# A change to a kernel

A Trainium2 kernel in Tile for eight cores. Each change is traced through the code before it is run; then its result is given, and at the end why.

## The inputs

From the reference program:

~~~python
kernel_name = 'mk_adj_resnorm_d2_adj_r2_dfb6c8'
~~~

The reference program's inputs, by name, type and shape, before any split over the cores:

~~~text
x: bfloat16 [128, 64, 384]
adj: bfloat16 [128, 64, 64]
L0_gnn_wq: bfloat16 [384, 384]
L0_gnn_bq: bfloat16 [384]
L0_gnn_wk: bfloat16 [384, 384]
L0_gnn_bk: bfloat16 [384]
L0_gnn_wv: bfloat16 [384, 384]
L0_gnn_bv: bfloat16 [384]
L0_gnn_wo: bfloat16 [384, 384]
L0_gnn_bo: bfloat16 [384]
L0_gnn_w1: bfloat16 [384, 1536]
L0_gnn_b1: bfloat16 [1536]
L0_gnn_w2: bfloat16 [1536, 384]
L0_gnn_b2: bfloat16 [384]
L0_gnn_alpha1: bfloat16 [384]
L0_gnn_gamma1: bfloat16 [384]
L0_gnn_alpha2: bfloat16 [384]
L0_gnn_gamma2: bfloat16 [384]
L1_gnn_Wl: bfloat16 [2, 384, 384]
L1_gnn_bl: bfloat16 [2, 384]
L1_gnn_Ws: bfloat16 [2, 384, 384]
L1_gnn_bs: bfloat16 [2, 384]
L1_gnn_Wr: bfloat16 [2, 384, 384]
L1_gnn_br: bfloat16 [2, 384]
L1_gnn_ln_w: bfloat16 [2, 384]
L1_gnn_ln_b: bfloat16 [2, 384]
~~~

## The kernel

This version passes the check below.

~~~python
import concourse.tile as tile
import concourse.bass as bass
from concourse import mybir
from concourse.libnrt import PhysicalAddress, get_dma_mask_from_physical, logical_to_physical_core_id
BF = mybir.dt.bfloat16
F32 = mybir.dt.float32
ACTF = mybir.ActivationFunctionType
ALU = mybir.AluOpType
AX = mybir.AxisListType
D = 384
NP = 4
SHARD = ("core_a", "core_b", "hbm")
def input_shard_spec():
    return {"x": (SHARD, None, None), "adj": (SHARD, None, None)}
SCHED = """
q0 v q0*9 z v a0 v a1 a0 q1*4 a1 a0 q1*2 a0 q1*2 a0 q1*2 a1 a2 a1 w*2 a2 a1 a0 w*2 m
a2 a3 a2 a1 a3 w*2 a2 w*2 f0*3 a2 f0*2 a3 f0*2 a3 f0*2 a3 f0*3 y0 a3 y0 y1 f1*4 y0 y1 f1*4 y1 f1*4
w*10 g00 y2 g01 g00*2 y2 g00 g01*2 g00 y2 g01 y3 g01 g02 g00 y3 g01 g02*2 g02 y3
"""
SCHED2 = """
g02 g03 g10 g03*2 g03 g02 g10*2 g03 g10 g11 g10 g03 g11*2 g11 g12 g11 g10 g12*2 g10 g12 g13 g12 g11 g13*2 g11 g13 g12 g13 g12 g13 g13
g00 g01 g02 g03 g10 g11 g12 g13 m
"""
def bc(ap, axis, n):
    a = ap.unsqueeze(axis)
    shape = list(a.shape)
    shape[axis] = n
    return a.to_broadcast(shape)
def kernel(tc: tile.TileContext, ins: dict, outs: list) -> None:
    nc = tc.nc
    out = outs[0].rearrange("b n d -> (b n) d")
    x = ins["x"].rearrange("b n d -> (b n) d")
    adj = ins["adj"]
    V, S, G, T = nc.vector, nc.scalar, nc.gpsimd, nc.tensor
    SC_ATT = 48 ** -0.5
    SC_GNN = 384 ** -0.5
    group = [list(range(8))]
    with tc.sbuf_pool(name="cst", bufs=1) as cst, tc.sbuf_pool(name="act", bufs=1) as act, tc.sbuf_pool(
        name="wk", bufs=2
    ) as wk, tc.psum_pool(name="ps", bufs=1) as ps:
        TAGS = {"m": 3, "s": 2, "t": 1, "o": 2}
        def P1(shape, dt, nm, tag="m"):
            return ps.tile(shape, dt, tag=tag, bufs=TAGS[tag], name=nm)
        NOSYNC = mybir.DependencyInfo(mybir.DependencyClass.NoSync, mybir.DependencyReason.DATA)
        x_sb = act.tile([128, 8, D], BF, name="x_sb")
        xr = x.rearrange("(t p) d -> p t d", p=128)
        nc.sync.dma_start(out=x_sb[:, 0:2, :], in_=xr[:, 0:2, :])
        rowsA = cst.tile([8, 128], BF, name="rowsA")
        V.memset(rowsA[:], 0.0)
        for nm, dst in (("L0_gnn_bq", rowsA[0:4]), ("L0_gnn_bk", rowsA[4:8])):
            nc.sync.dma_start(out=dst.rearrange("p (h c) -> p h c", h=2)[:, :, 0:48],
                              in_=ins[nm].rearrange("(p h c) -> p h c", h=2, c=48))
        nc.sync.dma_start(out=x_sb[:, 2:4, :], in_=xr[:, 2:4, :])
        def wload(nm, src, eng, kt=3, t=None):
            if t is None:
                t = cst.tile([128, kt, src.shape[1]], BF, name=nm)
            eng.dma_start(out=t[:, :, :], in_=src.rearrange("(k p) d -> p k d", p=128))
            return t
        rows = cst.tile([28, 128], BF, name="rows")
        V.memset(rows[0:4], 0.0)
        ident = cst.tile([128, 128], BF, name="ident")
        G.memset(ident[:], 0.0)
        G.affine_select(out=ident[:], in_=ident[:], compare_op=ALU.not_equal, fill=1.0, base=0,
                        pattern=[[-1, 128]], channel_multiplier=1)
        wqk_d = wk.tile([128, 2, 3, D], BF, name="wqk_d", tag="big", bufs=2)
        wq_d = wload("wq_d", ins["L0_gnn_wq"], nc.scalar, t=wqk_d[:, 0])
        wk_d = wload("wk_d", ins["L0_gnn_wk"], nc.scalar, t=wqk_d[:, 1])
        def vrow(eng, nm, r0, n):
            src = ins[nm] if isinstance(nm, str) else nm
            eng.dma_start(out=rows[r0:r0 + n], in_=src.rearrange("(r c) -> r c", c=128))
        for eng, nm, dst in ((nc.gpsimd, "L0_gnn_bv", rows[0:4]),):
            eng.dma_start(
                out=dst.rearrange("p (h c) -> p h c", h=2)[:, :, 0:48],
                in_=ins[nm].rearrange("(p h c) -> p h c", h=2, c=48),
            )
        for nm, r0, n in (("L0_gnn_b1", 4, 12), ("L0_gnn_alpha1", 16, 3), ("L0_gnn_gamma1", 19, 3),
                          (ins["L1_gnn_ln_w"][0], 22, 3), (ins["L1_gnn_ln_b"][0], 25, 3)):
            vrow(nc.gpsimd, nm, r0, n)
        wv_d = wload("wv_d", ins["L0_gnn_wv"], nc.sync)
        adjA = cst.tile([128, NP, 2, 64], BF, name="adjA")
        adjr = adj.rearrange("(q s) i j -> s i q j", s=2)
        for s in range(2):
            nc.sync.dma_start(out=adjA[s * 64:(s + 1) * 64].rearrange("p a g j -> p (a g) j"), in_=adjr[s])
        nc.sync.dma_start(out=x_sb[:, 4:8, :], in_=xr[:, 4:8, :])
        wo_p = cst.tile([128, 4, D], BF, name="wo_p")
        V.memset(wo_p[:], 0.0)
        wor = ins["L0_gnn_wo"].rearrange("(p h c) d -> h c p d", h=2, c=48)
        for hh in range(2):
            nc.sync.dma_start(out=wo_p[hh * 64:hh * 64 + 48], in_=wor[hh])
        def brow(nm, src):
            t = cst.tile([128, D], BF, name=nm)
            nc.sync.dma_start(out=t[:], in_=(src if isinstance(src, bass.AP) else src[:]).partition_broadcast(128))
            return t
        bo_r = brow("bo_r", ins["L0_gnn_bo"])
        al1_r = brow("al1_r", ins["L0_gnn_alpha1"])
        ga1_r = brow("ga1_r", ins["L0_gnn_gamma1"])
        b2_r = brow("b2_r", ins["L0_gnn_b2"])
        ga2_r = brow("ga2_r", ins["L0_gnn_gamma2"])
        w1 = wload("w1", ins["L0_gnn_w1"], nc.sync)
        wg_all = wk.tile([128, 6, 3, D], BF, name="wg_all", tag="big2", bufs=1)
        wg_raw = []
        for l in range(2):
            for ci, c in enumerate(("Wl", "Ws", "Wr")):
                wg_raw.append(wload(f"raw{c}{l}", ins[f"L1_gnn_{c}"][l], nc.sync, t=wg_all[:, l * 3 + ci]))
        w2 = wload("w2", ins["L0_gnn_w2"], nc.sync, kt=12)
        al2_r = brow("al2_r", ins["L0_gnn_alpha2"])
        blr = cst.tile([128, 2, D], BF, name="blr")
        bs_r = cst.tile([128, 2, D], BF, name="bs_r")
        for l in range(2):
            nc.sync.dma_start(out=blr[0:64, l, :], in_=ins["L1_gnn_bl"][l].partition_broadcast(64))
            nc.sync.dma_start(out=blr[64:128, l, :], in_=ins["L1_gnn_br"][l].partition_broadcast(64))
        for l in range(2):
            nc.sync.dma_start(out=bs_r[:, l, :], in_=ins["L1_gnn_bs"][l].partition_broadcast(128))
        lnw_r = brow("lnw_r", ins["L1_gnn_ln_w"][1])
        lnb_r = brow("lnb_r", ins["L1_gnn_ln_b"][1])
        wq_p = cst.tile([128, 3, 8, 64], BF, name="wq_p")
        wk_p = cst.tile([128, 3, 8, 64], BF, name="wk_p")
        V.memset(wq_p[:, :, :, 48:64], 0.0)
        V.memset(wk_p[:, :, :, 48:64], 0.0)
        neghalf = cst.tile([128, 8], F32, name="neghalf")
        V.memset(neghalf[:], -0.5)
        vbd = [cst.tile([128, 16, 2, 64], BF, name=f"vbd{i}") for i in range(2)]
        V.memset(vbd[0][:], 0.0)
        S.copy(out=wk_p[:, :, :, 0:48], in_=wk_d.rearrange("p k (h c) -> p k h c", c=48))
        V.tensor_copy(out=wq_p[:, :, :, 0:48], in_=wq_d.rearrange("p k (h c) -> p k h c", c=48))
        pv = cst.tile([128, 36], F32, name="pv")
        bqs = cst.tile([128, 4], F32, name="bqs")
        bvT = cst.tile([128, 4], BF, name="bvT")
        c_att = cst.tile([128, D], BF, name="c_att")
        BQ, BK, B1, AL1, GA1, LW, LB = 0, 4, 12, 24, 27, 30, 33
        def vecs():
            pa_ps = P1([128, 8], BF, "pa_ps", "o")
            T.transpose(pa_ps[:], rowsA[:], ident[0:8, 0:8])
            V.tensor_copy(out=pv[:, 0:8], in_=pa_ps[:])
            V.tensor_scalar(out=bqs[:], in0=pv[:, 0:4], scalar1=SC_ATT, scalar2=None, op0=ALU.mult)
            yield
            pv_ps = P1([128, 28], BF, "pv_ps", "o")
            T.transpose(pv_ps[:], rows[:], ident[0:28, 0:28])
            V.tensor_copy(out=pv[:, 8:36], in_=pv_ps[:])
            V.tensor_copy(out=bvT[:], in_=pv[:, 8:12])
            ca_ps = P1([128, D], F32, "ca_ps", "o")
            for hp in range(4):
                T.matmul(ca_ps[:], lhsT=bvT[:, hp:hp + 1].to_broadcast([128, 128]), rhs=wo_p[:, hp, :],
                         start=hp == 0, stop=hp == 3)
            V.tensor_tensor(out=c_att[:], in0=ca_ps[:], in1=bo_r[:], op=ALU.add)
            yield
        gb_r = cst.tile([128, D], BF, name="gb_r")
        G.tensor_tensor(out=gb_r[:], in0=ga1_r[:], in1=b2_r[:], op=ALU.add)
        def pow_rstd(v, n, nm):
            r = wk.tile([128, n], F32, name=nm + "r")
            G.tensor_tensor(out=r[:], in0=v[:], in1=neghalf[:, 0:n], op=ALU.pow)
            return r
        def rstd_of(var_ap, n, mulc, eps, nm):
            v = wk.tile([128, n], F32, name=nm + "v")
            V.tensor_scalar(out=v[:], in0=var_ap, scalar1=mulc, scalar2=eps, op0=ALU.mult, op1=ALU.add)
            return pow_rstd(v, n, nm)
        x1T = [act.tile([128, 3, 512], BF, name=f"x1T{c}") for c in range(2)]
        x1b = act.tile([128, 8, D], BF, name="x1b")
        st8 = {}
        warm = P1([128, 128], F32, "warm", "o")
        for i in range(26):
            T.matmul(warm[:], lhsT=ident[:], rhs=ident[:], start=True, stop=True)
        xTs, QKs = {}, {}
        def qkv(c):
            xT = wk.tile([128, 3, 512], BF, name="xT", bufs=2)
            xTs[c] = xT
            for p in range(2):
                xp = P1([128, 3, 256], BF, "xT_ps")
                for g in range(2):
                    for k in range(3):
                        T.transpose(xp[:, k, g * 128:(g + 1) * 128], x_sb[:, c * 4 + p * 2 + g, k * 128:(k + 1) * 128], ident[:])
                V.tensor_copy(out=xT[:, :, p * 256:(p + 1) * 256], in_=xp[:])
                yield
            QK = wk.tile([128, 2, 4, 512], BF, name="QK", tag="big", bufs=2)
            QKs[c] = QK
            QT, KT = QK[:, 0], QK[:, 1]
            for m in range(4):
                for (W, O, eng) in ((wq_p, QT, 0), (wk_p, KT, 1)):
                    qp = P1([128, 512], F32, "qk_ps")
                    for k in range(3):
                        T.matmul(qp[:], lhsT=W[:, k, 2 * m:2 * m + 2, :].rearrange("p h c -> p (h c)"), rhs=xT[:, k, :],
                                 start=k == 0, stop=k == 2)
                    if eng == 0:
                        S.activation(out=O[:, m, :], in_=qp[:], func=ACTF.Identity, bias=bqs[:, m:m + 1], scale=SC_ATT)
                    elif m % 2:
                        V.tensor_scalar(out=O[:, m, :], in0=qp[:], scalar1=pv[:, BK + m:BK + m + 1], scalar2=None, op0=ALU.add)
                    else:
                        S.activation(out=O[:, m, :], in_=qp[:], func=ACTF.Identity, bias=pv[:, BK + m:BK + m + 1])
                    yield
        def late():
            V.memset(vbd[1][:], 0.0)
            yield
        def attn(pr):
            c, pp = pr // 2, pr % 2
            t0 = pp * 256
            vb = vbd[pr % 2]
            for g in range(2):
                vp = P1([128, 384], F32, "v_ps")
                for s in range(2):
                    tk = t0 + g * 128 + s * 64
                    for k in range(3):
                        for hh in range(2):
                            T.matmul(
                                vp[hh * 64:(hh + 1) * 64, s * 192:(s + 1) * 192],
                                lhsT=xTs[c][:, k, tk:tk + 64],
                                rhs=wv_d[:, k, :].rearrange("p (a h c) -> p a h c", h=2, c=48)[:, :, hh, :],
                                start=k == 0, stop=k == 2)
                for hh in range(2):
                    S.copy(out=vb[hh * 64:(hh + 1) * 64, g * 8:(g + 1) * 8, hh, 0:48],
                           in_=vp[hh * 64:(hh + 1) * 64].rearrange("p (a c) -> p a c", c=48))
            sp = [P1([128, 8, 64], F32, f"s_ps{hh}", "s") for hh in range(2)]
            for g in range(2):
                for hp in range(4):
                    for s in range(2):
                        tk = t0 + g * 128 + s * 64
                        for hh in range(2):
                            T.matmul(
                                sp[hh][s * 64:(s + 1) * 64, g * 4 + hp, :],
                                lhsT=QKs[c][:, 0][hh * 64:hh * 64 + 48, hp, tk:tk + 64],
                                rhs=QKs[c][:, 1][hh * 64:hh * 64 + 48, hp, tk:tk + 64],
                                start=g == 0 and hp == 0, stop=False, skip_group_check=True)
            for hh in range(2):
                T.matmul(sp[hh][:].rearrange("p (g h) j -> p g h j", g=2), lhsT=ident[:], rhs=bc(adjA[:, pr], 2, 4),
                         start=False, stop=True, skip_group_check=True)
            mx = wk.tile([128, 2, 8], BF, name="mx")
            ee = wk.tile([128, 8, 2, 64], BF, name="ee")
            su = wk.tile([128, 16], F32, name="su")
            for hh in range(2):
                V.tensor_reduce(out=mx[:, hh, :], in_=sp[hh][:], axis=AX.X, op=ALU.max, negate=True)
            yield
            for hh in range(2):
                T.matmul(sp[hh][:], lhsT=ident[:], rhs=bc(mx[:, hh, :], 2, 64), start=False, stop=True, skip_group_check=True)
                st8["exp"] = S.activation(out=ee[:, :, hh, :], in_=sp[hh][:], func=ACTF.Exp)
            V.tensor_reduce(out=su[:], in_=ee[:].rearrange("p a h j -> p (a h) j"), axis=AX.X, op=ALU.add)
            rc = wk.tile([128, 16], BF, name="rc")
            with nc.allow_low_precision("bf16 softmax weights"):
                V.reciprocal(out=rc[:], in_=su[:])
            Pm = wk.tile([128, 16, 64], BF, name="Pm")
            eef = ee[:].rearrange("p a h j -> p (a h) j")
            V.tensor_tensor(out=Pm[:, 0:10], in0=eef[:, 0:10], in1=bc(rc[:, 0:10], 2, 64), op=ALU.mult)
            G.tensor_tensor(out=Pm[:, 10:16], in0=eef[:, 10:16], in1=bc(rc[:, 10:16], 2, 64), op=ALU.mult)
            yield
            ptp = P1([128, 8, 128], BF, "pt_ps", "t")
            for a in range(8):
                T.transpose(ptp[:, a, :], Pm[:, 2 * a:2 * a + 2].rearrange("p h j -> p (h j)"), ident[:])
            PT = wk.tile([128, 8, 128], BF, name="PT")
            V.tensor_copy(out=PT[:], in_=ptp[:])
            yield
            ssq = wk.tile([128, 2], F32, name="ssq")
            cTs = []
            r1s = []
            for g in range(2):
                t = pr * 2 + g
                cp = P1([128, 4, 128], F32, "c_ps", "o")
                for hp in range(4):
                    for s in range(2):
                        T.matmul(cp[:, hp, s * 64:(s + 1) * 64], lhsT=vb[:, g * 8 + s * 4 + hp].rearrange("p h c -> p (h c)"),
                                 rhs=PT[:, g * 4 + hp, s * 64:(s + 1) * 64], start=True, stop=True)
                cT = wk.tile([128, 4, 128], BF, name="cT", bufs=4)
                S.copy(out=cT[:], in_=cp[:])
                cTs.append(cT)
            yield
            for g in range(2):
                t = pr * 2 + g
                cT = cTs[g]
                xc = wk.tile([128, D], BF, name="xc", tag="p384", bufs=8)
                G.tensor_tensor(out=xc[:], in0=x_sb[:, t], in1=c_att[:], op=ALU.add)
                op_ = P1([128, D], F32, "o_ps", "o")
                for hp in range(4):
                    T.matmul(op_[:], lhsT=cT[:, hp, :], rhs=wo_p[:, hp, :], start=hp == 0, stop=hp == 3)
                r1 = wk.tile([128, D], BF, name="r1", tag="v384", bufs=14)
                V.tensor_tensor(out=r1[:], in0=op_[:], in1=xc[:], op=ALU.add)
                jk = wk.tile([128, D], BF, name="jk", tag="jk", bufs=1)
                S.activation(out=jk[:], in_=r1[:], func=ACTF.Square, accum_out=ssq[:, g:g + 1])
                r1s.append(r1)
            rs = rstd_of(ssq[:], 2, 1.0 / D, 1e-6, "rs1")
            xns = []
            for g in range(2):
                xn = wk.tile([128, D], BF, name="xn", tag="v384", bufs=14)
                V.tensor_scalar(out=xn[:], in0=r1s[g][:], scalar1=rs[:, g:g + 1], scalar2=None, op0=ALU.mult)
                xns.append(xn)
            yield
            xnp = P1([128, 3, 256], BF, "xn_ps", "t")
            for g in range(2):
                t = pr * 2 + g
                xn = xns[g]
                for k in range(3):
                    T.transpose(xnp[:, k, g * 128:(g + 1) * 128], xn[:, k * 128:(k + 1) * 128], ident[:])
                xa = wk.tile([128, D], BF, name="xa", tag="p384", bufs=8)
                G.tensor_tensor(out=xa[:], in0=xn[:], in1=al1_r[:], op=ALU.mult)
                G.tensor_tensor(out=x1b[:, t], in0=xa[:], in1=gb_r[:], op=ALU.add)
                G.tensor_tensor(out=x_sb[:, t], in0=x_sb[:, t], in1=ga2_r[:], op=ALU.add)
            for k in range(3):
                V.tensor_scalar(out=x1T[c][:, k, t0:t0 + 256], in0=xnp[:, k, :], scalar1=pv[:, AL1 + k:AL1 + k + 1],
                                scalar2=pv[:, GA1 + k:GA1 + k + 1], op0=ALU.mult, op1=ALU.add)
        def masks():
            m2 = cst.tile([128, 64], BF, name="m2")
            m3 = cst.tile([128, 64], BF, name="m3")
            id64 = cst.tile([128, 64], BF, name="id64")
            G.memset(m2[:], 1.0)
            G.memset(m3[:], 1.0)
            G.affine_select(out=m2[:], in_=m2[:], compare_op=ALU.is_gt, fill=0.0, base=0, pattern=[[-1, 64]], channel_multiplier=1)
            G.affine_select(out=m3[:], in_=m3[:], compare_op=ALU.is_gt, fill=0.0, base=64, pattern=[[1, 64]], channel_multiplier=-1)
            V.tensor_copy(out=m2[64:128], in_=m3[64:128])
            V.tensor_copy(out=id64[0:64], in_=ident[0:64, 0:64])
            V.tensor_copy(out=id64[64:128], in_=ident[64:128, 64:128])
            adjUL = cst.tile([128, NP * 2 * 2, 64], BF, name="adjUL")
            adjD = cst.tile([128, NP * 2, 64], BF, name="adjD")
            aT_ps = P1([128, NP, 2, 128], BF, "aT_ps")
            for p in range(NP):
                for g in range(2):
                    for c in range(2):
                        T.transpose(aT_ps[c * 64:(c + 1) * 64, p, g, :], adjA[:, p, g, :], ident[:])
            V.tensor_tensor(out=adjUL[:], in0=aT_ps[:].rearrange("p a g (s i) -> p (a g s) i", s=2), in1=bc(m2[:], 1, 16), op=ALU.mult)
            G.tensor_tensor(out=adjD[:], in0=adjA[:].rearrange("p a g j -> p (a g) j"), in1=bc(id64[:], 1, 8), op=ALU.mult)
            mk.update(adjUL=adjUL, adjD=adjD)
            yield
        mk = {}
        wT = [cst.tile([128, 3, D], BF, name=f"wT{i}") for i in range(6)]
        def gw():
            for i in range(6):
                for k in range(3):
                    wp = P1([128, 3, 128], BF, "w_ps")
                    for o in range(3):
                        T.transpose(wp[:, o, :], wg_raw[i][:, o, k * 128:(k + 1) * 128], ident[:])
                    (S.copy if k == 0 else V.tensor_copy)(out=wT[i][:, k, :], in_=wp[:].rearrange("p a b -> p (a b)"))
                    yield
        h0 = act.tile([128, 8, D], BF, name="h0")
        hT = [[wk.tile([128, 3, 256], BF, name=f"hT{l}_{p}", tag="hT", bufs=8) for p in range(NP)] for l in range(2)]
        fTs = {}
        def ff1(c):
            fT = wk.tile([128, 12, 512], BF, name="fT", tag="big", bufs=2)
            fTs[c] = fT
            for m in range(12):
                fp = P1([128, 512], F32, "f_ps")
                for k in range(3):
                    T.matmul(fp[:], lhsT=w1[:, k, m * 128:(m + 1) * 128], rhs=x1T[c][:, k, :], start=k == 0, stop=k == 2)
                st8["silu"] = S.activation(out=fT[:, m, :], in_=fp[:], func=ACTF.Silu, bias=pv[:, B1 + m:B1 + m + 1])
                tc.add_manual_dep(st8["silu"].ins, st8["exp"].ins.name, NOSYNC, reason="act table order")
                yield
        def ff2(pr):
            fT = fTs[pr // 2]
            ssq2 = wk.tile([128, 2], F32, name="ssq2")
            r2s = []
            for g in range(2):
                t = pr * 2 + g
                tk = (pr % 2) * 256 + g * 128
                f2 = P1([128, D], F32, "f2_ps", "o")
                for m in range(12):
                    T.matmul(f2[:], lhsT=fT[:, m, tk:tk + 128], rhs=w2[:, m, :], start=m == 0, stop=m == 11)
                r2 = wk.tile([128, D], BF, name="r2", tag="v384", bufs=14)
                V.tensor_tensor(out=r2[:], in0=f2[:], in1=x1b[:, t], op=ALU.add)
                jk = wk.tile([128, D], BF, name="jk2", tag="jk", bufs=1)
                S.activation(out=jk[:], in_=r2[:], func=ACTF.Square, accum_out=ssq2[:, g:g + 1])
                r2s.append(r2)
                if g == 0:
                    yield
            rs = rstd_of(ssq2[:], 2, 1.0 / D, 1e-6, "rs2")
            mv = wk.tile([128, 2, 2], F32, name="mv")
            ys = []
            for g in range(2):
                t = pr * 2 + g
                y = wk.tile([128, D], BF, name="y", tag="v384", bufs=14)
                V.scalar_tensor_tensor(out=y[:], in0=r2s[g][:], scalar=rs[:, g:g + 1], in1=al2_r[:], op0=ALU.mult, op1=ALU.mult)
                y2 = wk.tile([128, D], BF, name="y2", tag="v384", bufs=14)
                V.tensor_tensor(out=y2[:], in0=y[:], in1=x_sb[:, t], op=ALU.add)
                st = wk.tile([128, 6], F32, name="st", bufs=4)
                V.bn_stats(out=st[:], in_=y2[:])
                V.bn_aggr(out=mv[:, g, :], in_=st[:])
                ys.append(y2)
            rl = rstd_of(mv[:, :, 1], 2, 1.0, 1e-5, "rl")
            for g in range(2):
                t = pr * 2 + g
                V.tensor_scalar(out=h0[:, t], in0=ys[g][:], scalar1=mv[:, g, 0:1], scalar2=rl[:, g:g + 1],
                                op0=ALU.subtract, op1=ALU.mult)
            yield
            hp_ = P1([128, 3, 256], BF, "h_ps", "t")
            for g in range(2):
                t = pr * 2 + g
                for k in range(3):
                    T.transpose(hp_[:, k, g * 128:(g + 1) * 128], h0[:, t, k * 128:(k + 1) * 128], ident[:])
            V.tensor_copy(out=hT[0][pr][:], in_=hp_[:])
        outr = out.rearrange("(r t p) d -> t p r d", r=8, p=128)
        coll, falls = {}, []
        def gather(pr, fin, g0, g1):
            cc, recv = coll["cc"], coll["cc"].sems[pr + g0]
            cols = slice(g0 * D, g1 * D)
            fall = falls[pr]
            for arm in tc.SwitchCoreId([mybir.EngineType.Pool, mybir.EngineType.SP], n=128):
                r = arm.logical % 8
                if r:
                    dst = logical_to_physical_core_id(arm.logical - r)
                    cc.remote_dma(fall[:, r - 1, cols], fin[:].rearrange("p g d -> p (g d)")[:, cols], remote_sem=recv,
                                  pid=PhysicalAddress.from_phys(dst, node_id=arm.pa.node_id).pnc, routing_id=arm.pa.rid,
                                  dma_engine_mask=get_dma_mask_from_physical(arm.pa.phys, dst))
                else:
                    if pr == 0:
                        cc.wait_entry_barrier(synchronizes=[])
                    n = sum(get_dma_mask_from_physical(logical_to_physical_core_id(arm.logical + q), arm.pa.phys).bit_count()
                            for q in range(1, 8))
                    cc.wait_inc(recv, n, acquire=[fall[:, :, cols]])
                    for g in range(g0, g1):
                        nc.sync.dma_start(out=outr[pr * 2 + g][:, 0], in_=fin[:, g])
                    for g in range(g0, g1):
                        nc.sync.dma_start(out=outr[pr * 2 + g][:, 1:8], in_=fall[:, :, g * D:(g + 1) * D])
        def gnn(l, pr):
            Wl, Ws, Wr = wT[l * 3:(l + 1) * 3]
            h = hT[l][pr]
            up = P1([128, 2, 64], F32, "u_ps", "s")
            for k in range(3):
                for g in range(2):
                    for s in range(2):
                        tk = g * 128 + s * 64
                        T.matmul(up[s * 64:(s + 1) * 64, g, :], lhsT=h[:, k, tk:tk + 64], rhs=h[:, k, tk:tk + 64],
                                 start=k == 0 and g == 0, stop=k == 2, skip_group_check=True)
            nm = wk.tile([128, 2], F32, name="nm")
            V.tensor_reduce(out=nm[:], in_=up[:], axis=AX.X, op=ALU.max)
            nms = wk.tile([128, 2], F32, name="nms")
            V.tensor_scalar(out=nms[:], in0=nm[:], scalar1=-SC_GNN, scalar2=None, op0=ALU.mult)
            e = wk.tile([128, 2, 64], BF, name="e")
            z = wk.tile([128, 2], F32, name="z")
            for g in range(2):
                ei = S.activation(out=e[:, g, :], in_=up[:, g, :], func=ACTF.Exp, bias=nms[:, g:g + 1], scale=SC_GNN,
                                  accum_out=z[:, g:g + 1])
                tc.add_manual_dep(ei.ins, st8["silu"].ins.name, NOSYNC, reason="act table order")
            yield
            hlrs = []
            for g in range(2):
                tk = g * 128
                hlr = wk.tile([128, 2, D], BF, name="hlr", bufs=5)
                hlrs.append(hlr)
                for s in range(2):
                    lr = P1([128, D], F32, "lr_ps")
                    for k in range(3):
                        for ci, W in enumerate((Wl, Wr)):
                            T.matmul(lr[ci * 64:(ci + 1) * 64, :], lhsT=h[:, k, tk + s * 64:tk + s * 64 + 64], rhs=W[:, k, :],
                                     start=k == 0, stop=k == 2)
                    V.tensor_tensor(out=hlr[:, s, :], in0=lr[:], in1=blr[:, l, :], op=ALU.add)
                yield
            ep = P1([128, 2, 128], BF, "e_ps", "s")
            for g in range(2):
                for c in range(2):
                    T.transpose(ep[c * 64:(c + 1) * 64, g, :], e[:, g, :], ident[:])
            UL = wk.tile([128, 2, 128], BF, name="UL")
            V.tensor_tensor(out=UL[:], in0=ep[:],
                            in1=mk["adjUL"][:, pr * 4:pr * 4 + 4, :].rearrange("p (g s) i -> p g (s i)", g=2), op=ALU.mult)
            dl = wk.tile([128, 64], BF, name="dl", bufs=1)
            sd = wk.tile([128, 2], F32, name="sd")
            dg = wk.tile([128, 2], F32, name="dg")
            for g in range(2):
                V.scalar_tensor_tensor(out=dl[:], in0=e[:, g, :], scalar=1.0, in1=mk["adjD"][:, pr * 2 + g, :],
                                       op0=ALU.mult, op1=ALU.mult, accum_out=dg[:, g:g + 1])
            for g in range(2):
                V.scalar_tensor_tensor(out=dl[:], in0=e[:, g, :], scalar=1.0, in1=adjA[:, pr, g, :],
                                       op0=ALU.mult, op1=ALU.mult, accum_out=sd[:, g:g + 1])
            den = wk.tile([128, 2], F32, name="den")
            V.scalar_tensor_tensor(out=den[:], in0=z[:], scalar=1e-10, in1=sd[:], op0=ALU.mult, op1=ALU.add)
            den2 = wk.tile([128, 2], F32, name="den2")
            V.tensor_tensor(out=den2[:], in0=den[:], in1=den[:], op=ALU.mult)
            yield
            mv = wk.tile([128, 2, 2], F32, name="mvg")
            cs, rls = [], []
            last = l == 1 and pr == NP - 1
            for g in range(2):
                tk = g * 128
                hlr = hlrs[g]
                hs_ps = P1([128, D], F32, "hs_ps")
                T.matmul(hs_ps[:], lhsT=ident[:], rhs=bs_r[:, l, :], start=True, stop=False)
                for k in range(3):
                    T.matmul(hs_ps[:], lhsT=h[:, k, tk:tk + 128], rhs=Ws[:, k, :], start=False, stop=k == 2)
                hsd = wk.tile([128, D], BF, name="hsd", bufs=4)
                S.activation(out=hsd[:], in_=hs_ps[:], func=ACTF.Identity, scale=dg[:, g:g + 1])
                cx = P1([128, D], F32, "cx_ps", "o")
                T.matmul(cx[:], lhsT=ident[:], rhs=hsd[:], start=True, stop=False, skip_group_check=True)
                for s in range(2):
                    T.matmul(cx[s * 64:(s + 1) * 64, :], lhsT=UL[:, g, s * 64:(s + 1) * 64], rhs=hlr[:, s, :],
                             start=False, stop=True, skip_group_check=True)
                st = wk.tile([128, 6], F32, name="stg", bufs=4)
                V.bn_stats(out=st[:], in_=cx[:])
                V.bn_aggr(out=mv[:, g, :], in_=st[:])
                cs.append(cx)
                if last:
                    vv = wk.tile([128, 1], F32, name="vv1")
                    V.scalar_tensor_tensor(out=vv[:], in0=den2[:, g:g + 1], scalar=1e-12, in1=mv[:, g, 1:2], op0=ALU.mult, op1=ALU.add)
                    rls.append(pow_rstd(vv, 1, "rl1"))
            if last:
                yield
                fin = wk.tile([128, 2, D], BF, name="fin", bufs=2)
                for g in range(2):
                    t = pr * 2 + g
                    t1 = wk.tile([128, D], BF, name="t1", tag="p384", bufs=8)
                    V.scalar_tensor_tensor(out=t1[:], in0=cs[g][:], scalar=mv[:, g, 0:1], in1=lnw_r[:], op0=ALU.subtract, op1=ALU.mult)
                    t2 = wk.tile([128, D], BF, name="t2", tag="p384", bufs=8)
                    V.scalar_tensor_tensor(out=t2[:], in0=t1[:], scalar=rls[g][:], in1=lnb_r[:], op0=ALU.mult, op1=ALU.add)
                    y = wk.tile([128, D], BF, name="yf", tag="v384", bufs=14)
                    V.scalar_tensor_tensor(out=y[:], in0=t2[:], scalar=0.0, in1=h0[:, t], op0=ALU.max, op1=ALU.add)
                    st = wk.tile([128, 6], F32, name="stf", bufs=4)
                    V.bn_stats(out=st[:], in_=y[:])
                    mf = wk.tile([128, 2], F32, name="mf1")
                    V.bn_aggr(out=mf[:], in_=st[:])
                    rf = rstd_of(mf[:, 1:2], 1, 1.0, 1e-5, "rf1")
                    V.tensor_scalar(out=fin[:, g], in0=y[:], scalar1=mf[:, 0:1], scalar2=rf[:], op0=ALU.subtract, op1=ALU.mult)
                yield
                for g in range(2):
                    gather(pr, fin, g, g + 1)
                return
            vv = wk.tile([128, 2], F32, name="vv")
            V.scalar_tensor_tensor(out=vv[:], in0=den2[:], scalar=1e-12, in1=mv[:, :, 1], op0=ALU.mult, op1=ALU.add)
            rl = pow_rstd(vv, 2, "rlg")
            nmr = wk.tile([128, 2], F32, name="nmr")
            V.scalar_tensor_tensor(out=nmr[:], in0=mv[:, :, 0], scalar=-1.0, in1=rl[:], op0=ALU.mult, op1=ALU.mult)
            ns = []
            for g in range(2):
                n_ = wk.tile([128, D], BF, name="n_", tag="v384", bufs=14)
                S.activation(out=n_[:], in_=cs[g][:], func=ACTF.Identity, scale=rl[:, g:g + 1], bias=nmr[:, g:g + 1])
                ns.append(n_)
            yield
            if l == 0:
                np_ = P1([128, 3, 256], BF, "n_ps", "t")
                for g in range(2):
                    for k in range(3):
                        T.transpose(np_[:, k, g * 128:(g + 1) * 128], ns[g][:, k * 128:(k + 1) * 128], ident[:])
                for k in range(3):
                    S.activation(out=hT[1][pr][:, k, :], in_=np_[:, k, :], func=ACTF.Relu,
                                 scale=pv[:, LW + k:LW + k + 1], bias=pv[:, LB + k:LB + k + 1])
                return
            E = G
            mf = wk.tile([128, 2, 2], F32, name="mvf")
            ys = []
            for g in range(2):
                t = pr * 2 + g
                q1 = wk.tile([128, D], BF, name="q1", tag="p384", bufs=8)
                E.tensor_tensor(out=q1[:], in0=ns[g][:], in1=lnw_r[:], op=ALU.mult)
                q2 = wk.tile([128, D], BF, name="q2", tag="p384", bufs=8)
                E.tensor_tensor(out=q2[:], in0=q1[:], in1=lnb_r[:], op=ALU.add)
                y = wk.tile([128, D], BF, name="yf", tag="v384", bufs=14)
                V.scalar_tensor_tensor(out=y[:], in0=q2[:], scalar=0.0, in1=h0[:, t], op0=ALU.max, op1=ALU.add)
                st = wk.tile([128, 6], F32, name="stf", bufs=4)
                V.bn_stats(out=st[:], in_=y[:])
                V.bn_aggr(out=mf[:, g, :], in_=st[:])
                ys.append(y)
            rf = rstd_of(mf[:, :, 1], 2, 1.0, 1e-5, "rlf")
            fin = wk.tile([128, 2, D], BF, name="fin", bufs=2)
            for g in range(2):
                V.tensor_scalar(out=fin[:, g], in0=ys[g][:], scalar1=mf[:, g, 0:1], scalar2=rf[:, g:g + 1],
                                op0=ALU.subtract, op1=ALU.mult)
            yield
            gather(pr, fin, 0, 2)
        gens = {"w": gw(), "m": masks(), "v": vecs(), "z": late()}
        for c in range(2):
            gens[f"q{c}"] = qkv(c)
            gens[f"f{c}"] = ff1(c)
        for p in range(NP):
            gens[f"a{p}"] = attn(p)
            gens[f"y{p}"] = ff2(p)
            for l in range(2):
                gens[f"g{l}{p}"] = gnn(l, p)
        def drive(sched):
            for tok in sched.split():
                n, _, k = tok.partition("*")
                for _ in range(int(k or 1)):
                    next(gens[n], None)
        drive(SCHED)
        for p, (tag, bufs) in enumerate((("big", 2), ("big", 2), ("big2", 1), ("fall", 1))):
            falls.append(wk.tile([128, 7, 2 * D], BF, name=f"fall{p}", tag=tag, bufs=bufs))
        with tc.collective(replica_groups=group, shared_outs=[f[:] for f in falls], sems=NP + 1) as cc:
            coll["cc"] = cc
            drive(SCHED2)
        for g_ in gens.values():
            assert next(g_, 0) == 0
~~~

## The check

Each version is built for the chip and then run in the instruction-level simulator with its race detector on. The run must end, and the outputs must be finite and agree with the reference within bounds. A version can fail by a data race, a semaphore race, a deadlock, NaN or inf, wrong values, a read of memory that it has not written, or a refusal by the build. The simulator fills memory that was never written with NaN and refuses most reads of bytes that still belong to an earlier tile. Tile gives a tile its slot at its first write; tiles of one tag take their slots in the order in which the code first writes them, while other ready work may be reordered; a deadlock over slots is found when the kernel is built. The race detector takes semaphore waits and drains, with what follows from them, as order. Queue order serves between TensorE's matmuls and transposes, except in the row-tile case below; on another engine it does not order a compute instruction's write after an earlier compute instruction's read, whatever the distance. It also counts as data races, when nothing orders them, two engines on one PSUM bank and 32-partition quadrant, reads included; two matmuls from different row tiles of one tiling mode into one bank and quadrant; and two Pool instructions in which different Q7 cores both read or both write the same 16 partitions, the cores being counted from each operand's start partition. A wait on an engine's compute instruction covers its earlier compute instructions. Most reads of SBUF or PSUM bytes last written under another tensor's name are refused, padding included.

## Change 1, to the kernel above

~~~diff
--- before.py
+++ after.py
@@ -15,10 +15,13 @@
 SCHED = """
 q0 v q0*9 z v a0 v a1 a0 q1*4 a1 a0 q1*2 a0 q1*2 a0 q1*2 a1 a2 a1 w*2 a2 a1 a0 w*2 m
 a2 a3 a2 a1 a3 w*2 a2 w*2 f0*3 a2 f0*2 a3 f0*2 a3 f0*2 a3 f0*3 y0 a3 y0 y1 f1*4 y0 y1 f1*4 y1 f1*4
-w*10 g00 y2 g01 g00*2 y2 g00 g01*2 g00 y2 g01 y3 g01 g02 g00 y3 g01 g02*2 g02 y3
+w*10
+"""
+SCHED1 = """
+g00 y2 g00*6 y2 g01*7 g00 y3 y2 g02*2 g01 g02*5 y3
 """
 SCHED2 = """
-g02 g03 g10 g03*2 g03 g02 g10*2 g03 g10 g11 g10 g03 g11*2 g11 g12 g11 g10 g12*2 g10 g12 g13 g12 g11 g13*2 g11 g13 g12 g13 g12 g13 g13
+g10*7 g02 y3 g03*3 g10 g03*4 g10 g11*7 g03 g12*3 g11 g12*4 g11 g13*3 g12 g13*3 g12 g13*3
 g00 g01 g02 g03 g10 g11 g12 g13 m
 """
 def bc(ap, axis, n):
@@ -135,7 +138,8 @@
             V.tensor_scalar(out=bqs[:], in0=pv[:, 0:4], scalar1=SC_ATT, scalar2=None, op0=ALU.mult)
             yield
             pv_ps = P1([128, 28], BF, "pv_ps", "o")
-            T.transpose(pv_ps[:], rows[:], ident[0:28, 0:28])
+            tp = T.transpose(pv_ps[:], rows[:], ident[0:28, 0:28])
+            tc.add_manual_dep(tp.ins, st8["qk"].ins.name, NOSYNC, reason="late loads")
             V.tensor_copy(out=pv[:, 8:36], in_=pv_ps[:])
             V.tensor_copy(out=bvT[:], in_=pv[:, 8:12])
             ca_ps = P1([128, D], F32, "ca_ps", "o")
@@ -178,7 +182,7 @@
                 for (W, O, eng) in ((wq_p, QT, 0), (wk_p, KT, 1)):
                     qp = P1([128, 512], F32, "qk_ps")
                     for k in range(3):
-                        T.matmul(qp[:], lhsT=W[:, k, 2 * m:2 * m + 2, :].rearrange("p h c -> p (h c)"), rhs=xT[:, k, :],
+                        st8["qk"] = T.matmul(qp[:], lhsT=W[:, k, 2 * m:2 * m + 2, :].rearrange("p h c -> p (h c)"), rhs=xT[:, k, :],
                                  start=k == 0, stop=k == 2)
                     if eng == 0:
                         S.activation(out=O[:, m, :], in_=qp[:], func=ACTF.Identity, bias=bqs[:, m:m + 1], scale=SC_ATT)
@@ -423,20 +427,35 @@
                 ei = S.activation(out=e[:, g, :], in_=up[:, g, :], func=ACTF.Exp, bias=nms[:, g:g + 1], scale=SC_GNN,
                                   accum_out=z[:, g:g + 1])
                 tc.add_manual_dep(ei.ins, st8["silu"].ins.name, NOSYNC, reason="act table order")
-            yield
-            hlrs = []
-            for g in range(2):
-                tk = g * 128
-                hlr = wk.tile([128, 2, D], BF, name="hlr", bufs=5)
-                hlrs.append(hlr)
+            dl = wk.tile([128, 64], BF, name="dl", bufs=1)
+            sd = wk.tile([128, 2], F32, name="sd")
+            dg = wk.tile([128, 2], F32, name="dg")
+            for g in range(2):
+                V.scalar_tensor_tensor(out=dl[:], in0=e[:, g, :], scalar=1.0, in1=mk["adjD"][:, pr * 2 + g, :],
+                                       op0=ALU.mult, op1=ALU.mult, accum_out=dg[:, g:g + 1])
+            yield
+            hlrs = [wk.tile([128, 2, D], BF, name="hlr", bufs=5) for _ in range(2)]
+            hsds = []
+            def lr_(g):
                 for s in range(2):
                     lr = P1([128, D], F32, "lr_ps")
                     for k in range(3):
                         for ci, W in enumerate((Wl, Wr)):
-                            T.matmul(lr[ci * 64:(ci + 1) * 64, :], lhsT=h[:, k, tk + s * 64:tk + s * 64 + 64], rhs=W[:, k, :],
-                                     start=k == 0, stop=k == 2)
-                    V.tensor_tensor(out=hlr[:, s, :], in0=lr[:], in1=blr[:, l, :], op=ALU.add)
-                yield
+                            T.matmul(lr[ci * 64:(ci + 1) * 64, :], lhsT=h[:, k, g * 128 + s * 64:g * 128 + s * 64 + 64],
+                                     rhs=W[:, k, :], start=k == 0, stop=k == 2)
+                    V.tensor_tensor(out=hlrs[g][:, s, :], in0=lr[:], in1=blr[:, l, :], op=ALU.add)
+            def hs_(g):
+                hs_ps = P1([128, D], F32, "hs_ps")
+                T.matmul(hs_ps[:], lhsT=ident[:], rhs=bs_r[:, l, :], start=True, stop=False)
+                for k in range(3):
+                    T.matmul(hs_ps[:], lhsT=h[:, k, g * 128:(g + 1) * 128], rhs=Ws[:, k, :], start=False, stop=k == 2)
+                hsd = wk.tile([128, D], BF, name="hsd", bufs=4)
+                S.activation(out=hsd[:], in_=hs_ps[:], func=ACTF.Identity, scale=dg[:, g:g + 1])
+                hsds.append(hsd)
+            lr_(0)
+            yield
+            hs_(0)
+            yield
             ep = P1([128, 2, 128], BF, "e_ps", "s")
             for g in range(2):
                 for c in range(2):
@@ -444,12 +463,10 @@
             UL = wk.tile([128, 2, 128], BF, name="UL")
             V.tensor_tensor(out=UL[:], in0=ep[:],
                             in1=mk["adjUL"][:, pr * 4:pr * 4 + 4, :].rearrange("p (g s) i -> p g (s i)", g=2), op=ALU.mult)
-            dl = wk.tile([128, 64], BF, name="dl", bufs=1)
-            sd = wk.tile([128, 2], F32, name="sd")
-            dg = wk.tile([128, 2], F32, name="dg")
-            for g in range(2):
-                V.scalar_tensor_tensor(out=dl[:], in0=e[:, g, :], scalar=1.0, in1=mk["adjD"][:, pr * 2 + g, :],
-                                       op0=ALU.mult, op1=ALU.mult, accum_out=dg[:, g:g + 1])
+            yield
+            hs_(1)
+            yield
+            lr_(1)
             for g in range(2):
                 V.scalar_tensor_tensor(out=dl[:], in0=e[:, g, :], scalar=1.0, in1=adjA[:, pr, g, :],
                                        op0=ALU.mult, op1=ALU.mult, accum_out=sd[:, g:g + 1])
@@ -462,18 +479,10 @@
             cs, rls = [], []
             last = l == 1 and pr == NP - 1
             for g in range(2):
-                tk = g * 128
-                hlr = hlrs[g]
-                hs_ps = P1([128, D], F32, "hs_ps")
-                T.matmul(hs_ps[:], lhsT=ident[:], rhs=bs_r[:, l, :], start=True, stop=False)
-                for k in range(3):
-                    T.matmul(hs_ps[:], lhsT=h[:, k, tk:tk + 128], rhs=Ws[:, k, :], start=False, stop=k == 2)
-                hsd = wk.tile([128, D], BF, name="hsd", bufs=4)
-                S.activation(out=hsd[:], in_=hs_ps[:], func=ACTF.Identity, scale=dg[:, g:g + 1])
                 cx = P1([128, D], F32, "cx_ps", "o")
-                T.matmul(cx[:], lhsT=ident[:], rhs=hsd[:], start=True, stop=False, skip_group_check=True)
+                T.matmul(cx[:], lhsT=ident[:], rhs=hsds[g][:], start=True, stop=False, skip_group_check=True)
                 for s in range(2):
-                    T.matmul(cx[s * 64:(s + 1) * 64, :], lhsT=UL[:, g, s * 64:(s + 1) * 64], rhs=hlr[:, s, :],
+                    T.matmul(cx[s * 64:(s + 1) * 64, :], lhsT=UL[:, g, s * 64:(s + 1) * 64], rhs=hlrs[g][:, s, :],
                              start=False, stop=True, skip_group_check=True)
                 st = wk.tile([128, 6], F32, name="stg", bufs=4)
                 V.bn_stats(out=st[:], in_=cx[:])
@@ -561,10 +570,13 @@
                 for _ in range(int(k or 1)):
                     next(gens[n], None)
         drive(SCHED)
+        with tc.manual_schedule(engines={mybir.EngineType.PE}):
+            drive(SCHED1)
         for p, (tag, bufs) in enumerate((("big", 2), ("big", 2), ("big2", 1), ("fall", 1))):
             falls.append(wk.tile([128, 7, 2 * D], BF, name=f"fall{p}", tag=tag, bufs=bufs))
         with tc.collective(replica_groups=group, shared_outs=[f[:] for f in falls], sems=NP + 1) as cc:
             coll["cc"] = cc
-            drive(SCHED2)
+            with tc.manual_schedule(engines={mybir.EngineType.PE}):
+                drive(SCHED2)
         for g_ in gens.values():
             assert next(g_, 0) == 0
~~~

### Trace

1. The diff, in order.
   - `SCHED` loses its g/y tail, which becomes `SCHED1`. `SCHED2` is rewritten.
   - `vecs` adds a NoSync edge from the `pv_ps` transpose (PSUM tag "o") to `st8["qk"]`.
   - `qkv` stores its latest matmul in `st8["qk"]`.
   - `gnn` moves `dl`, `sd`, `dg` and the `dg` sums into part 1.
   - The lr and hs work becomes `lr_(g)` and `hs_(g)` (PSUM tag "m"; wk tags hlr with 5 slots, hsd with 4), with new yields.
   - The cx loop reads `hsds[g]` and `hlrs[g]`.
   - `SCHED1` and `SCHED2` are driven under `manual_schedule` for PE, which fixes PE's issue order.

2. Is `st8["qk"]` set when the second `v` part runs? The tokens are `q0 v q0*9 z v`. qkv yields twice for xT and 8 times for qk, so ten q0 steps end on m=3, the wk_p matmul. The key exists, and the recorded matmul precedes the transpose in the code.

3. Could that edge form a cycle? The qk matmuls need xT, wq_p and wk_p and a slot of tag "m". Their evacuations need `bqs` and `pv[:, 0:8]`, which come from the first `v` part (`pa_ps`). None needs `pv_ps`, `c_att` or a later "o" tile. The edge joins two PE instructions, so NoSync is enough for what it asks, and `pv_ps` still has its own data dependencies. No cycle.

4. Count the gnn parts. Yields follow e/dg (1), lr_(0) (2), hs_(0) (3), UL (4), hs_(1) (5), den2 (6) and ns or cx (7). Layer 0 ends in part 8. Layer 1 yields after `fin` (8) and gathers in part 9. The last gnn also has 9.
   - g00: 1+6+1 = 8. g01: 7+1 = 8. g02: 2+5, then 1 in `SCHED2` = 8. g03: 3+4+1 = 8.
   - g10: 7+1+1 = 9. g11: 7+1+1 = 9. g12: 3+4+1+1 = 9. g13: 3+3+3 = 9.
   - y2: 3 calls in `SCHED1`. y3: 2 there and 1 in `SCHED2`. ff2 has three parts.

   Every generator ends, so `assert next(g_, 0) == 0` holds. The trailing g tokens fall on finished generators, and `next(gens[n], None)` absorbs them.

5. Are producers traced before consumers? `hT[0][2]` is written in the third y2, which stands before `g02*2`. `hT[0][3]` comes from the third y3, before `g03*3`. `hT[1][0]` and `hT[1][1]` come from part 8 of g00 and g01 in `SCHED1`. `hT[1][2]` comes from the `g02` right after `g10*7`, and g12 starts later. `hT[1][3]` comes from the last g03, before `g12*3`. `mk["adjD"]`, now read in part 1, is set by `m` in `SCHED`. All reads find a writer earlier in the code.

6. Can `dl`, with `bufs=1`, block? It is first written in part 1 and last written in part 6, so a second gnn's part 1 inside another's parts 1–6 would want the only slot. Run the interleavings: `g02*2 g01 g02*5` puts only g01's part 8 inside. `g03*3 g10 g03*4` puts g10's part 8 inside. `g12*3 g11 g12*4` has g11's part 8, and `g13*3 g12 g13*3` has g12's part 8. No part 1 falls inside another span, and g00 runs parts 2–7 with `y2` alone before them. The span of `dl` never overlaps another.

7. Fixed PE order against PSUM slots. Suspicion: a tile held across a later first write on PE that its own release needs.
   - "m" (3): `lr` is freed by V's add, `hs_ps` by S's Identity, each using data already produced. Part 6 takes two.
   - "s" (2): `up` is freed by the max and the Exp of part 1, `ep` by UL in part 4.
   - "t" (1): `h_ps` and `np_` are evacuated in the part that writes them.
   - "o" (2): part 7 takes two cx. Normally S's `n_` frees them in the same part. For g13 they live into part 8's `t1`; no "o" write comes between, since the last `g13*3` is contiguous. `f2_ps` is freed by r2.

   In program order the live count never exceeds the slots, so program order itself is a schedule without a cycle.

8. SBUF rings whose lifetimes changed. `hlrs` makes both tiles early, but slots come at first write: `hlrs[0]` in part 2, `hlrs[1]` in part 6, both read in part 7. At most 2 of 5 are live. `hsd`: parts 3 and 5 to part 7, 2 of 4. `dg`: part 1 to part 5, 2 slots, one live. `v384`: around y2, at most r2 (2), y and y2 (4), and n_ of g00 and g01 (4), so 10 of 14. `fin`: g12's is written in part 8 and g13's in its part 8, after g12's gather; the older ones need only their own gathers.

9. Do the values hold? `lr_` keeps rows `g*128 + s*64` and both column halves; `hs_` keeps `h[:, k, g*128:(g+1)*128]` and `start=True` on the bias matmul. Each hs or lr chain has its own "m" tile, so one chain's start clears no other live chain's bank, as the Trainium skill's PSUM page describes the zero region. `hsds` is appended in order 0, 1, so `hsds[g]` fits. Matmuls contract over 128 partitions, so no new row-tile pair appears. `dl` is only scratch; the accumulators `dg` and `sd` are separate tiles.

10. Does any moved wait vanish? `dg` on V to S's scale, UL to cx and hlr to cx remain tile dependencies that Tile turns into semaphores. The removed block carried no explicit wait.

11. Falls and gathers. `fall0` and `fall1` take the "big" slots after fT0 and fT1. The fT readers are y parts 1 and 2, all within `SCHED1` at the latest; y3's third part reads only `h0`. wg_all's readers end with `w*10`. The gathers stay in order 0 to 3, so `wait_entry_barrier` at pr 0 comes first. Senders do not wait on the root, and the root's `wait_inc` counts only their increments.

12. The body of `manual_schedule`, and how it treats the Pool/SP `SwitchCoreId` arms inside it, is not printed; only PE is named. No guess is made.

13. Weighing: no fault found. The riskiest new access is the one-slot `dl` stretched over parts 1 to 6 under a fixed PE order; the token string `g12*3 g11 g12*4 g11 g13*3`, with only finished part-6 neighbours inside each span, closes it. The forecast is a pass.

Verdict before the run: it passes the check (chance of passing: 83 in 100).

### Result

The version passed the check.

## Why change 1 passed

A near version deadlocked:

~~~text
concourse.bass_interp.DeadlockException: Deadlock detected!
Tile s_ps0_412 (needed by I-414, InstMatmult from kernel.py::217) is waiting for a slot of tag 's' of pool 'ps' (bufs=2); all of that tag's slots are held by s_ps0_341, s_ps1_342.
If the tiles on a line above must be live at the same time, raise bufs= for their tag or give some of them another tag.
Core 0, ins I-415, InstMatmult from kernel.py::217 deadlocked waiting for instruction I-414, InstMatmult from kernel.py::217 to start in instruction I-415
Core 0, ins I-416, InstMatmult from kernel.py::217 deadlocked waiting for instruction I-415, InstMatmult from kernel.py::217 to start in instruction I-416
[cut]
~~~

From that version to this one (the hunks that bear on the fault; 5 others are left out):

~~~diff
--- before.py
+++ after.py
@@ -16,8 +16,11 @@
 q0 v q0*9 z v a0 v a1 a0 q1*4 a1 a0 q1*2 a0 q1*2 a0 q1*2 a1 a2 a1 w*2 a2 a1 a0 w*2 m
 a2 a3 a2 a1 a3 w*2 a2 w*2 f0*3 a2 f0*2 a3 f0*2 a3 f0*2 a3 f0*3 y0 a3 y0 y1 f1*4 y0 y1 f1*4 y1 f1*4
-w*10 g00 y2 g01 g00*2 y2 g00 g01*2 g00 y2 g01 y3 g01 g02 g00 y3 g01 g02*2 g02 y3
+w*10
+"""
+SCHED1 = """
+g00 y2 g00*6 y2 g01*7 g00 y3 y2 g02*2 g01 g02*5 y3
 """
 SCHED2 = """
-g02 g03 g10 g03*2 g03 g02 g10*2 g03 g10 g11 g10 g03 g11*2 g11 g12 g11 g10 g12*2 g10 g12 g13 g12 g11 g13*2 g11 g13 g12 g13 g12 g13 g13
+g10*7 g02 y3 g03*3 g10 g03*4 g10 g11*7 g03 g12*3 g11 g12*4 g11 g13*3 g12 g13*3 g12 g13*3
 g00 g01 g02 g03 g10 g11 g12 g13 m
 """
@@ -561,6 +570,7 @@
                 for _ in range(int(k or 1)):
                     next(gens[n], None)
+        drive(SCHED)
         with tc.manual_schedule(engines={mybir.EngineType.PE}):
-            drive(SCHED)
+            drive(SCHED1)
         for p, (tag, bufs) in enumerate((("big", 2), ("big", 2), ("big2", 1), ("fall", 1))):
             falls.append(wk.tile([128, 7, 2 * D], BF, name=f"fall{p}", tag=tag, bufs=bufs))
~~~

The place most likely to break is PE order against the two slots of PSUM tag "s". One attn takes both slots in part 1 (`s_ps0`, `s_ps1`) and frees them only after part 2, where PE's `bc(mx[:, hh, :], 2, 64)` matmul is followed by the Exp.

`SCHED` says `a0 v a1 a0`, so a1's first score matmul is written before a0's part 2. With PE fixed to code order that matmul waits for a slot, and the matmul that leads to freeing one stands behind it. The near version drove `SCHED` inside `manual_schedule`. Its message fits: `s_ps0_412` waits while `s_ps0_341, s_ps1_342` hold the tag. The pair is likely a1 and a0; the message does not name them.

Here `drive(SCHED)` stands outside, so PE's ready work may be reordered, and a0's part 2 can run ahead of a1's scores. The kernel before the change was protected the same way.

Only `SCHED1` and `SCHED2` are fixed. There each gnn writes `u_ps` and `e_ps` in parts 1 and 4 and evacuates each in the same part. The two `cx` are freed in part 7, or for g13 in part 8, with no "o" write between.

The deciding rule comes from the message and the stated slot rule: under a fixed order, no tile may need a slot whose release stands later on that queue.

The trace in hindsight. Step 7 decided it: it asks for "a tile held across a later first write on PE that its own release needs" and clears all four PSUM tags in the fixed part. One sentence of step 9 is false: not every lr chain has its own "m" tile, since the `Wl` and `Wr` chains of one `lr` are open together in one bank. Their starts spare each other because they write different 32-partition quadrants, partitions 0 to 63 and 64 to 127. Step 11's "Senders do not wait on the root" is unsupported, since a collective's peers wait for its ready signals; the order of the gathers does not rest on it. The recount gives 8 parts for each layer-0 gnn and 9 for each layer-1 gnn, as step 4 has it. What the trace leaves unsaid is that `SCHED` itself could not stand such an order and is kept outside the block. Step 13 ranks the one-slot `dl` as riskiest; the near run shows PSUM tag "s" under fixed PE order to be the place. Step 12 rested on unprinted behaviour of `manual_schedule` around the Pool/SP arms; the pass settles that it builds and runs in the simulator. A chip run is not run.

To carry over. When an engine's order is pinned over interleaved generators, replay that order tag by tag, counting the tag's slots, and check that each tile's release needs no instruction standing later on the same queue than the first write of the tile that needs its slot. Check also which stretches were left outside the pin because they rely on reordering.
